# A change to a kernel

A Trainium2 kernel in raw Bass. Each change is traced through the code before it is run; then its result is given, and at the end why.

## The inputs

From the reference program:

~~~python
kernel_name = 'mk_xattn_seq_d1_seqx_r4_4a12cb'
~~~

The reference program's inputs, by name, type and shape:

~~~text
x: float32 [4, 512, 320]
ctx_2048: float32 [4, 512, 512]
fside_Bx4x4_0: float32 [4, 4, 4]
L0_xattn_w_q: float32 [320, 320]
L0_xattn_w_k: float32 [512, 320]
L0_xattn_w_v: float32 [512, 320]
L0_xattn_w_k_ip: float32 [512, 320]
L0_xattn_w_v_ip: float32 [512, 320]
L0_xattn_w_out: float32 [320, 320]
L0_xattn_b_out: float32 [320]
~~~

## The kernel

This version passes the check below. Parts that the changes do not touch are left out, as marked.

~~~python
import concourse.bass as bass
from concourse import mybir
from contextlib import ExitStack
def cross_attention_kernel(
    nc: bass.Bass,
    x: bass.AP,
    x_t: bass.AP,
    ctx_t: bass.AP,
    ctx_ip_t: bass.AP,
    bbox: bass.AP,
    w_q: bass.AP,
    w_k: bass.AP,
    w_v: bass.AP,
    w_k_ip: bass.AP,
    w_v_ip: bass.AP,
    w_out: bass.AP,
    b_out: bass.AP,
    grid: bass.AP,
    eye: bass.AP,
    out: bass.AP,
):
    fp32 = mybir.dt.float32
    bf16 = mybir.dt.bfloat16
    ALU = mybir.AluOpType
    ACT = mybir.ActivationFunctionType
    AX = mybir.AxisListType
    B, S, D = x.shape
    C = ctx_t.shape[1]
    H, DH, NIP = 20, D // 20, 8
    T = ctx_t.shape[2] - NIP
    NEG = -10000.0
    GH = 4
    NG = H // GH
    NT = 4
    QT, KT = S // NT, T // NT
    HT = 128 // DH
    NC = C // 128
    TILES = [(t, min(128, D - 128 * t)) for t in range((D + 127) // 128)]
    ND = len(TILES)
    PAIRS = [(0, 0), (1, 0), (2, 0), (0, 1), (1, 1), (0, 2), (1, 2)]
    SR = DH * len(PAIRS)
    STEPS, SLOTS = NG * NT, GH
    UNITS = STEPS * SLOTS
    LEAD = 6
    SCALE = float(DH) ** -0.5
    PLAN = {
        (0, 1): ("pt", 0), (0, 3): ("q", 0), (1, 1): ("pt", 1), (1, 3): ("k", 0),
        (2, 1): ("mt", 1), (2, 2): ("oip", 0), (2, 3): ("ips", 1), (3, 0): ("oip", 1), (3, 2): ("q", 1),
        (4, 1): ("oip", 2), (4, 3): ("k", 1), (5, 2): ("f", 0), (6, 1): ("mt", 2), (6, 2): ("f", 1),
        (6, 3): ("ips", 2), (7, 1): ("qk", 2), (8, 2): ("f", 2), (9, 1): ("v", 0), (10, 1): ("mt", 3),
        (10, 3): ("ips", 3), (11, 1): ("v", 1), (13, 1): ("v", 2), (14, 1): ("mt", 4),
        (14, 3): ("ips", 4), (15, 1): ("v", 3), (18, 1): ("mt", 0), (18, 3): ("ips", 0),
        (19, 3): ("f", 3),
    }
    FIRST = {(0, 1): ("kip", 0), (3, 3): ("vip", 0), (4, 1): ("ips_first", 0)}
    NEXT = ("q", "k", "qk", "v")
    LAST = ("pt", "oip", "f")
    PROLOGUE = ([("q", 0), ("k", 0), ("q", 1), ("k", 1), ("qk", 2)] + [("v", i) for i in range(NT)]
                + [("mt", 0)])
    EPILOGUE = ([("pt", 0), ("pt", 1)] + [("oip", i) for i in range(ND)]
                + [("f", i) for i in range(NT)])
    PROJ = [("q", 0), ("k", 0), ("q", 1), ("k", 1), ("qk", 2)]
    NP = len(PROJ)
    PROJ_OF = [(0, 1), (2, 3), (4,)]
    def plan(has_last, has_next):
        def kept(task):
            if task[0] in NEXT or task in (("mt", 0), ("ips", 0)):
                return has_next
            return has_last or task[0] not in LAST
        kept_tasks = {at: task for at, task in PLAN.items() if kept(task)}
        if not has_last:
            kept_tasks.update(FIRST)
            kept_tasks[5, 2] = kept_tasks.pop((2, 3))
        return kept_tasks
    def batch_of(task, b):
        if task[0] in NEXT or task in (("mt", 0), ("ips", 0)):
            return b + 1
        return b - 1 if task[0] in LAST else b
    class Turns:
        def __init__(self, tasks, half, odd):
            self.place = {task: n for n, task in enumerate(tasks)}
            self.half, self.odd, self.count = half, odd, len(tasks)
        def has(self, task):
            return task in self.place
        def bank(self, task):
            return (self.place[task] + self.odd) % 2
        def uses(self, task):
            return self.half + (self.place[task] + self.odd) // 2
        def done(self, task):
            return self.half * 2 + self.odd + self.place[task] + 1
    N0 = len(PROLOGUE)
    N1 = len(plan(False, True))
    NB = len(PLAN)
    assert NB % 2 == 0
    def turns(b, has_last, has_next):
        tasks = [plan(has_last, has_next)[at] for at in sorted(plan(has_last, has_next))]
        if not has_last:
            return Turns(tasks, N0 // 2, N0 % 2)
        return Turns(tasks, (N0 + N1) // 2 + (b - 1) * (NB // 2), (N0 + N1) % 2)
    PRO = Turns(PROLOGUE, 0, 0)
    before_end = N0 + N1 + (B - 2) * NB + len(plan(True, False))
    EPI = Turns(EPILOGUE, before_end // 2, before_end % 2)
    ctx = ExitStack()
    with ctx:
        def sb(name, shape, dt=fp32):
            return ctx.enter_context(nc.sbuf_tensor(name, shape, dt))
        def pb(name):
            return ctx.enter_context(nc.psum_tensor(name, [128, 512], fp32))
        def sem(name):
            return ctx.enter_context(nc.semaphore(name))
# ... lines 111 to 121 left out
        qst = sb("qst", [128, H, S], bf16)
        kst = sb("kst", [128, H, T], bf16)
# ... lines 124 to 129 left out
        P = sb("P", [KT, 2, GH, S])
        og = sb("og", [128, 2, S])
        num = sb("num", [128, ND, S])
        den = sb("den", [128, ND, S])
        oT = sb("oT", [128, ND, S])
        xres = sb("xres", [128, NT, D])
        ob = sb("ob", [128, NT, D])
        cipT = sb("cipT", [128, NC, B * NIP])
        kipr = sb("kipr", [128, ND, B * NIP])
        kipp = sb("kipp", [128, 3, ND, B * NIP], bf16)
        kipst = sb("kipst", [SR, H, B * NIP], bf16)
# ... lines 141 to 143 left out
        ips = sb("ips", [128, NT, H * NIP])
# ... lines 145 to 151 left out
        anyin = sb("anyin", [128, B * NT])
        mask = sb("mask", [128, B, NT, NIP])
        parts_d = nc.dram_tensor("parts_scratch", [NP, 3, 128, S], bf16, kind="Internal").ap()
        kip_d = nc.dram_tensor("kip_scratch", [3, ND, 128, B * NIP], bf16, kind="Internal").ap()
        vip_d = nc.dram_tensor("vip_scratch", [B * NIP, D], fp32, kind="Internal").ap()
        og_d = nc.dram_tensor("og_scratch", [NG, GH, 2, DH, S], fp32, kind="Internal").ap()
        st_bank = [pb(f"st_bank{i}") for i in range(2)]
        mx_bank = [pb(f"mx_bank{i}") for i in range(2)]
        pv_bank = [pb(f"pv_bank{i}") for i in range(2)]
# ... lines 161 to 165 left out
        zeroed_v, zeroed_p, idb_made = sem("zeroed_v"), sem("zeroed_p"), sem("idb_made")
        work_done = sem("work_done")
        work_free = [sem(f"work_free{i}") for i in range(2)]
# ... lines 169 to 177 left out
        st_done, exp_done, pv_done = sem("st_done"), sem("exp_done"), sem("pv_done")
        og_made, og_out = sem("og_made"), sem("og_out")
        placed = [sem(f"placed{t}") for t in range(ND)]
        den_inv, normed = sem("den_inv"), sem("normed")
        kip_first, kip_step, kip_parts, kip_out, kip_in = (sem("kip_first"), sem("kip_step"),
                                                           sem("kip_parts"), sem("kip_out"), sem("kip_in"))
        vip_out, vblocks_in, vb_made = sem("vip_out"), sem("vblocks_in"), sem("vb_made")
# ... lines 185 to 192 left out
        def _(sp):
            def load_x(b):
                for t, rows in TILES:
                    sp.dma_start(xT[0:rows, t, :], x_t[b, 128 * t:128 * t + rows]).then_inc(x_in, 16)
            def load_ctx(b):
                sp.dma_start(cT[:, :, :], ctx_t[b].rearrange("(c p) n -> p c n", p=128)).then_inc(c_in, 16)
            def store_parts(i, b):
                sp.wait_ge(parts_made, NP * b + i + 1)
                if not (isinstance(b, int) and b == 0):
                    sp.wait_ge(stacked[i // 2], 16 * 2 * len(PAIRS) * b)
                sp.dma_start(parts_d[i].rearrange("i r s -> r i s"), parts[:, i]).then_inc(parts_out[i], 16)
            def fill_stacks(t, b, units_done):
                for i in PROJ_OF[t]:
                    sp.wait_ge(parts_out[i], 16 * (b + 1))
                if units_done is None:
                    sp.wait_ge(zeroed_v, 6)
                else:
                    sp.wait_ge(st_done, units_done)
                rows = TILES[t][1]
                for kind, stack, width in ((0, qst, S), (1, kst, T)):
                    tile, r = (2 * t + kind, 0) if rows == 128 else (NP - 1, kind * rows)
                    for slot, pair in enumerate(PAIRS):
                        sp.dma_start(
                            stack[slot * DH:(slot + 1) * DH, t * HT:t * HT + rows // DH, :],
                            parts_d[tile, pair[kind], r:r + rows, 0:width].rearrange("(h d) s -> d h s", d=DH),
                        ).then_inc(stacked[t], 16)
            def put_maxima(n, g, tn):
                sp.wait_ge(work_free[tn.bank(("mt", g))], tn.uses(("mt", g)) + 1)
                for i in range(3):
                    sp.dma_start(qst[SR + i:SR + i + 1, g * GH:(g + 1) * GH, :].rearrange("o h s -> o (h s)"),
                                 mT[i * GH * NT:(i + 1) * GH * NT, :]).then_inc(m_rows, 16)
            def place_output(b, g, tn=None):
                n = NG * b + g
                sp.wait_ge(og_made, n + 1)
                if g == 0 and tn.has(("oip", 2)):
                    sp.wait_ge(work_free[tn.bank(("oip", 2))], tn.uses(("oip", 2)) + 1)
                sp.dma_start(og_d[g].rearrange("j c d s -> (j c d) s"), og[:, g % 2]).then_inc(og_out, 16)
                sp.wait_ge(og_out, 16 * (n + 1))
                t, r = g // 2, (g % 2) * GH * DH
                for c, dst in ((0, num), (1, den)):
                    for j in range(1):
                        sp.dma_start(dst[r:r + GH * DH, t, :], og_d[g, :, c]).then_inc(placed[t], 16)
            def load_residual(b):
                sp.dma_start(xres[:, :, :], x[b].rearrange("(n p) d -> p n d", p=QT)).then_inc(xres_in, 16)
            def store_output(b, i, tn):
                sp.wait_ge(work_free[tn.bank(("f", i))], tn.uses(("f", i)) + 1)
                sp.dma_start(out[b, i * QT:(i + 1) * QT], ob[:, i]).then_inc(stored, 16)
            def store_image_prompt(tn):
                sp.wait_ge(kip_parts, 1)
                for i in range(3):
                    for t, rows in TILES:
                        sp.dma_start(kip_d[i, t, 0:rows], kipp[0:rows, i, t]).then_inc(kip_out, 16)
                sp.wait_ge(kip_out, 16 * 3 * ND)
                for slot, pair in enumerate(PAIRS):
                    for t, rows in TILES:
                        sp.dma_start(kipst[slot * DH:(slot + 1) * DH, t * HT:t * HT + rows // DH, :],
                                     kip_d[pair[1], t, 0:rows].rearrange("(h d) m -> d h m", d=DH)).then_inc(kip_in, 16)
                sp.wait_ge(work_free[tn.bank(("vip", 0))], tn.uses(("vip", 0)) + 1)
                sp.dma_start(vip_d, vips[:, :]).then_inc(vip_out, 16)
            def lay_blocks():
                sp.wait_ge(vip_out, 16)
                sp.wait_ge(zeroed_p, 2)
                for h in range(H):
                    t, r = h // HT, h % (2 * HT) * NIP
                    sp.dma_start(vblocks[r:r + NIP, :, t, h % HT * DH:(h % HT + 1) * DH],
                                 vip_d.rearrange("(b k) c -> k b c", k=NIP)[:, :, h * DH:(h + 1) * DH]).then_inc(vblocks_in, 16)
            def iteration(b, has_last, has_next):
                tn = turns(b, has_last, has_next)
                for s in range(STEPS):
                    if s == 0 and has_last:
                        place_output(b - 1, NG - 1)
                    if s == 1 and has_last:
                        store_parts(4, b)
                        fill_stacks(2, b, UNITS * b)
                    if s == 1 and not has_last:
                        store_image_prompt(tn)
                    if s % 4 == 3 and (has_next or s < STEPS - 1):
                        put_maxima(0, (s + 1) // 4 % NG, tn)
                    if s == 4:
                        if not has_last:
                            lay_blocks()
                    if s == 4 and has_next:
                        store_parts(0, b + 1)
                        store_parts(1, b + 1)
                    if s == 10 and has_last:
                        for i in range(NT - 1):
                            store_output(b - 1, i, tn)
                    if s == 8 and has_next:
                        store_parts(2, b + 1)
                        store_parts(3, b + 1)
                        fill_stacks(0, b + 1, UNITS * b + 32)
                    if s == 8 and has_next and not (isinstance(b, int) and b == B - 2):
                        sp.wait_ge(work_done, tn.done(("qk", 2)))
                        load_x(b + 2)
                    if s % 4 == 2 and s > 4:
                        place_output(b, s // 4 - 1, tn)
                    if s == 16 and has_next:
                        fill_stacks(1, b + 1, UNITS * b + 64)
                        if not (isinstance(b, int) and b == B - 2):
                            sp.wait_ge(work_done, tn.done(("v", NT - 1)))
                            load_ctx(b + 2)
                if has_last:
                    store_output(b - 1, NT - 1, tn)
                load_residual(b)
            load_x(0)
            sp.dma_start(wq[:, 0:2, :], w_q[0:256].rearrange("(t p) d -> p t d", p=128)).then_inc(wq_in, 16)
            sp.dma_start(wq[0:TILES[-1][1], ND - 1, :], w_q[256:D]).then_inc(wq_in, 16)
            load_ctx(0)
            sp.dma_start(idf[:, :], eye).then_inc(eye_in, 16)
# ... lines 302 to 305 left out
            for i in range(2, NP):
                store_parts(i, 0)
            fill_stacks(1, 0, None)
            fill_stacks(2, 0, None)
            sp.wait_ge(work_done, PRO.done(("v", NT - 1)))
            put_maxima(0, 0, PRO)
            load_x(1)
            load_ctx(1)
            for t, rows in TILES:
                sp.dma_start(wo[0:rows, t, :], w_out[128 * t:128 * t + rows]).then_inc(wo_in, 16)
            sp.dma_start(bias[:, :], b_out.unsqueeze(0).broadcast_to([128, D])).then_inc(bias_in, 16)
            iteration(0, False, True)
            for b in range(1, B - 1):
                iteration(b, True, True)
            iteration(B - 1, True, False)
            place_output(B - 1, NG - 1)
            for i in range(NT):
                store_output(B - 1, i, EPI)
            sp.wait_ge(stored, 16 * NT * B)
            for t in range(ND):
                sp.wait_ge(stacked[t], 16 * 2 * len(PAIRS) * B)
        @block.tensor
        def _(pe):
            def taken(task, tn):
                pe.wait_ge(work_free[tn.bank(task)], tn.uses(task) + 1)
            def task(which, b, tn):
                kind, i = which
# ... lines 333 to 359 left out
                elif kind == "mt":
                    pe.wait_ge(m_parts, NG * b + i + 1)
                    last = nc.tensor.transpose(bank[:, :].bitcast(bf16)[0:3 * GH * NT, 0:128], mparts[:, :], idb[:, :])
                elif kind in ("ips", "ips_first"):
                    if kind == "ips_first":
                        pe.wait_ge(kip_in, 16 * ND * len(PAIRS))
                    for n in range(NT):
                        for j in range(GH):
                            h = i * GH + j
# ... lines 369 to 372 left out
                elif kind == "pt":
                    pe.wait_ge(ip_probs, b + 1)
                    cols = min(128, H * NIP - 128 * i)
                    for n in range(NT):
# ... lines 377 to 406 left out
            def st(b, s, j):
                g, kt = s // NT, s % NT
                h = g * GH + j
                i = UNITS * b + s * SLOTS + j
                if kt == 0 and j == 0:
                    pe.wait_ge(m_rows, 48 * (NG * b + g + 1))
                if not (isinstance(i, int) and i < 2):
                    pe.wait_ge(exp_done, i - 1)
                nc.tensor.matmul(st_bank[j % 2][0:KT, :], kst[:, h, kt * KT:(kt + 1) * KT], qst[:, h, :],
                                 start=True, stop=True).then_inc(st_done, 1)
            def mx(b, u, j):
                g, n = u // NT, u % NT
                h = g * GH + j
                i = UNITS * b + u * SLOTS + j
                if n == 0 and j == 0 and g % 2 == 0:
                    pe.wait_ge(stacked[g // 2], 16 * 2 * len(PAIRS) * (b + 1))
                if not (isinstance(i, int) and i < 2):
                    pe.wait_ge(mx_read, i - 1)
                nc.tensor.matmul(mx_bank[j % 2][:, 0:T], qst[0:SR, h, n * QT:(n + 1) * QT], kst[0:SR, h, :],
                                 start=True, stop=True).then_inc(mx_done, 1)
# ... lines 427 to 438 left out
            def iteration(b, has_last, has_next):
                tn = turns(b, has_last, has_next)
                tasks = plan(has_last, has_next)
                for s in range(STEPS):
                    for j in range(SLOTS):
                        st(b, s, j)
                        u = s + LEAD
                        if u < STEPS:
                            mx(b, u, j)
                        elif has_next:
                            mx(b + 1, u - STEPS, j)
                        if (s, j) in tasks:
                            which = tasks[s, j]
                            task(which, batch_of(which, b), tn)
                        if j == 1 and s > 0:
                            pv(b, s - 1)
                pv(b, STEPS - 1)
            pe.wait_ge(zeroed_v, 4)
            pe.wait_ge(wq_in, 32)
            for which in PROLOGUE:
                if which == ("k", 0):
                    pe.wait_ge(wk_in, 16)
                if which == ("v", 0):
                    pe.wait_ge(wv_in, 16)
                if which[0] == "v":
                    for j in range(SLOTS):
                        mx(0, which[1], j)
                if which == ("mt", 0):
                    pe.wait_ge(idb_made, 1)
                task(which, 0, PRO)
            pe.wait_ge(wo_in, 16 * ND)
            for u in range(NT, LEAD):
                for j in range(SLOTS):
# ... lines 472 to 480 left out
            def copy_out(dst, src, which, tn):
                nc.scalar.activation(dst, src, ACT.Copy).then_inc(work_free[tn.bank(which)], 1)
            def task(which, b, tn):
                kind, i = which
                if kind in ("oip", "f"):
                    return
                bank = work[tn.bank(which)]
                act.wait_ge(work_done, tn.done(which))
                if which in PROJ:
                    n = PROJ.index(which)
                    if not (isinstance(b, int) and b == 0):
                        act.wait_ge(parts_out[n], 16 * b)
                    nc.scalar.activation(parts[:, n, 0, :], bank[:, :], ACT.Copy).then_inc(first_part, 1)
                elif kind == "v":
                    if i == 0 and not (isinstance(b, int) and b == 0):
                        act.wait_ge(values_made, NG * b)
                    copy_out(vst[:, i, :], bank[0:KT, 0:D], which, tn)
                elif kind == "mt":
                    n = NG * b + i
                    if not (isinstance(n, int) and n == 0):
                        act.wait_ge(m_rows, 48 * n)
                    copy_out(mT[:, :], bank[:, :].bitcast(bf16)[0:3 * GH * NT, 0:128], which, tn)
                elif kind in ("ips", "ips_first"):
                    if not (isinstance(b, int) and b == 0):
                        act.wait_ge(ip_masked, b)
                    nc.scalar.activation(ips[:, :, i * GH * NIP:(i + 1) * GH * NIP],
                                         bank[:, 0:NT * GH * NIP].rearrange("p (n c) -> p n c", n=NT),
                                         ACT.Copy, scale=SCALE).then_inc(work_free[tn.bank(which)], 1)
                elif kind == "pt":
                    cols = min(128, H * NIP - 128 * i)
                    copy_out(pT[0:cols, i, :], bank[0:cols, :], which, tn)
                elif kind == "kip":
                    for t, rows in TILES:
                        nc.scalar.activation(kipp[0:rows, 0, t], bank[0:rows, t * B * NIP:(t + 1) * B * NIP],
                                             ACT.Copy).then_inc(kip_first, 1)
                elif kind == "vip":
                    copy_out(vips[:, :], bank[0:B * NIP, 0:D], which, tn)
            def exp(b, s, j):
                i = UNITS * b + s * SLOTS + j
                act.wait_ge(st_done, i + 1)
                step = STEPS * b + s
                if j == 0 and not (isinstance(step, int) and step < 2):
                    act.wait_ge(pv_done, step - 1)
                nc.scalar.activation(P[:, s % 2, j, :], st_bank[j % 2][0:KT, :], ACT.Exp,
                                     scale=SCALE).then_inc(exp_done, 1)
            def take_output(b, g):
                n = NG * b + g
                act.wait_ge(pv_done, NT * (n + 1))
                earlier = n - {0: 1, 1: 3}.get(g, 2)
                if not (isinstance(earlier, int) and earlier < 0):
                    act.wait_ge(og_out, 16 * (earlier + 1))
                nc.scalar.activation(og[:, g % 2, :], pv_bank[g % 2][:, :], ACT.Copy).then_inc(og_made, 1)
            def iteration(b, has_last, has_next):
                tn = turns(b, has_last, has_next)
                tasks = plan(has_last, has_next)
                for s in range(STEPS):
                    for j in range(SLOTS):
                        exp(b, s, j)
                        if (s, j) in tasks:
                            which = tasks[s, j]
                            task(which, batch_of(which, b), tn)
                        if j == 2 and s > 0 and s % NT == 0:
                            take_output(b, s // NT - 1)
                        if (s, j) == (1, 2) and not has_last:
                            act.wait_ge(work_done, tn.done(("kip", 0)))
                            act.dma_start(wip[:, :, :], w_v_ip.rearrange("(c p) d -> p c d", p=128)).then_inc(wip_in, 16)
                        if (s, j) == (17, 0):
                            act.wait_ge(ip_shifted, b + 1)
                            nc.scalar.activation(ipp[:, :, :], ipp[:, :, :], ACT.Exp).then_inc(ip_exp, 1)
                take_output(b, NG - 1)
# ... lines 551 to 565 left out
        def _(dve):
            def task(which, b, tn):
                kind, i = which
                if kind not in ("q", "k", "qk", "oip", "f", "kip"):
                    return
                bank = work[tn.bank(which)]
                free = work_free[tn.bank(which)]
                if which in PROJ:
                    p = PROJ.index(which)
                    n = NP * b + p
                    dve.wait_ge(first_part, n + 1)
                    if not (isinstance(n, int) and n < 2):
                        dve.wait_ge(parts_made, n if p == 0 else n - 1)
                    nc.vector.tensor_tensor(resid[:, p % 2, :], bank[:, :], parts[:, p, 0, :],
                                            ALU.subtract).then_inc(free, 1)
                    dve.wait_ge(free, tn.uses(which) + 1)
                    nc.vector.tensor_copy(parts[:, p, 1, :], resid[:, p % 2, :]).then_inc(second_part, 1)
                elif kind == "oip":
                    rows = TILES[i][1]
                    dve.wait_ge(work_done, tn.done(which))
                    dve.wait_ge(normed, ND * b + i + 1)
                    nc.vector.tensor_tensor(oT[0:rows, i, :], bank[0:rows, :], num[0:rows, i, :],
                                            ALU.add).then_inc(free, 1)
                elif kind == "f":
                    dve.wait_ge(work_done, tn.done(which))
                    if i == 0:
                        dve.wait_ge(res_made, b + 1)
                        if not (isinstance(b, int) and b == 0):
                            dve.wait_ge(stored, 16 * NT * b)
                    nc.vector.tensor_tensor(ob[:, i, :], bank[:, 0:D], xres[:, i, :], ALU.add).then_inc(free, 1)
                elif kind == "kip":
                    w = B * NIP
                    dve.wait_ge(kip_first, ND)
                    for t, rows in TILES:
                        nc.vector.tensor_tensor(kipr[0:rows, t], bank[0:rows, t * w:(t + 1) * w],
                                                kipp[0:rows, 0, t], ALU.subtract).then_inc(kip_step, 1)
                    dve.wait_ge(kip_step, ND)
                    for t, rows in TILES:
                        nc.vector.tensor_copy(kipp[0:rows, 1, t], kipr[0:rows, t]).then_inc(kip_step, 1)
                    dve.wait_ge(kip_step, 2 * ND)
                    for t, rows in TILES:
                        last = nc.vector.tensor_tensor(kipp[0:rows, 2, t], kipr[0:rows, t], kipp[0:rows, 1, t], ALU.subtract)
                        if t < ND - 1:
                            last.then_inc(kip_step, 1)
                    last.then_inc(kip_parts, 1)
                    dve.wait_ge(kip_parts, 1)
                    nc.vector.memset(kipr[0:1, 0, 0:1], 0.0).then_inc(free, 1)
            def row_max(b, u, j):
                n = u % NT
                i = UNITS * b + u * SLOTS + j
                dve.wait_ge(mx_done, i + 1)
                nc.vector.tensor_reduce(mrow[:, j * NT + n:j * NT + n + 1], mx_bank[j % 2][:, 0:T],
                                        axis=AX.X, op=ALU.max).then_inc(mx_read, 1)
            def cut_maxima(b, g):
                n = NG * b + g
                w = GH * NT
                dve.wait_ge(mx_read, UNITS * b + (g + 1) * NT * SLOTS)
                nc.vector.tensor_scalar(mparts[:, 0:w], mrow[:, :], -1.0, None, ALU.mult).then_inc(m_step, 1)
                dve.wait_ge(m_step, 3 * n + 1)
                nc.vector.scalar_tensor_tensor(out=mres[:, :], in0=mrow[:, :], scalar=-1.0, in1=mparts[:, 0:w],
                                               op0=ALU.mult, op1=ALU.subtract).then_inc(m_step, 1)
                dve.wait_ge(m_step, 3 * n + 2)
                nc.vector.tensor_copy(mparts[:, w:2 * w], mres[:, :]).then_inc(m_step, 1)
                dve.wait_ge(m_step, 3 * n + 3)
                nc.vector.tensor_tensor(mparts[:, 2 * w:3 * w], mres[:, :], mparts[:, w:2 * w],
                                        ALU.subtract).then_inc(m_parts, 1)
            def invert_den(b, t, n):
                rows = TILES[t][1]
                if n == 0:
                    dve.wait_ge(placed[t], (b + 1) * (64 if t < 2 else 32))
                part = den[0:rows, t, n * QT:(n + 1) * QT]
                nc.vector.reciprocal(part, part).then_inc(den_inv, 1)
            def iteration(b, has_last, has_next):
                tn = turns(b, has_last, has_next)
                tasks = plan(has_last, has_next)
                for s in range(STEPS):
                    for j in range(SLOTS):
                        u = s + LEAD
                        if u < STEPS:
                            row_max(b, u, j)
                        elif has_next:
                            row_max(b + 1, u - STEPS, j)
                        if j == SLOTS - 1 and s % NT == 1:
                            if u < STEPS:
                                cut_maxima(b, u // NT)
                            elif has_next:
                                cut_maxima(b + 1, u // NT - NG)
                        if (s, j) in tasks:
                            which = tasks[s, j]
                            task(which, batch_of(which, b), tn)
                        if j == 0 and s in (1, 2) and has_last:
                            invert_den(b - 1, 2, 2 * s - 2)
                            invert_den(b - 1, 2, 2 * s - 1)
                        if j == 2 and s in (11, 12):
                            invert_den(b, 0, 2 * s - 22)
                            invert_den(b, 0, 2 * s - 21)
                        if (s, j) == (16, 0):
                            dve.wait_ge(ip_masked, b + 1)
                            nc.vector.tensor_reduce(ipmax[:, :], ipp[:, :, :].rearrange("p n (h k) -> p (n h) k", k=NIP),
                                                    axis=AX.X, op=ALU.max).then_inc(ip_max, 1)
                        if s == 19:
                            invert_den(b, 1, j)
                        if (s, j) == (18, 0):
                            dve.wait_ge(ip_exp, b + 1)
                            nc.vector.tensor_reduce(ipden[:, :], ipp[:, :, :].rearrange("p n (h k) -> p (n h) k", k=NIP),
                                                    axis=AX.X, op=ALU.add).then_inc(ip_step, 1)
                            dve.wait_ge(ip_step, b + 1)
                            nc.vector.reciprocal(ipden[:, :], ipden[:, :]).then_inc(ip_inv, 1)
            for padded in (xT, wq, wo, oT):
                nc.vector.memset(padded[TILES[-1][1]:128, ND - 1, :], 0.0).then_inc(zeroed_v, 1)
            nc.vector.memset(qst[96:128, :, :].rearrange("p h s -> p (h s)"), 0.0).then_inc(zeroed_v, 1)
            nc.vector.memset(kst[96:128, :, :].rearrange("p h s -> p (h s)"), 1.0).then_inc(zeroed_v, 1)
            for which in PROLOGUE:
                if which[0] == "v":
                    for j in range(SLOTS):
                        row_max(0, which[1], j)
                if which == ("v", 0):
                    dve.wait_ge(eye_in, 16)
                    nc.vector.tensor_copy(idb[:, :], idf[:, :]).then_inc(idb_made, 1)
                if which == ("mt", 0):
                    cut_maxima(0, 0)
# ... lines 687 to 705 left out
            mask_rows = mask[:, :, :, :].rearrange("p b n k -> p (b n) k")
            nc.vector.tensor_scalar(mask_rows[:, :, 4:8], inside, 1.0, -NEG, ALU.subtract, ALU.mult).then_inc(mask_made, 1)
            dve.wait_ge(box_step, 4 * B + 4)
            nc.vector.tensor_scalar(mask_rows[:, :, 0:4], anyin[:, :].unsqueeze(2).broadcast_to([128, B * NT, 4]),
                                    NEG, None, ALU.mult).then_inc(mask_made, 1)
            iteration(0, False, True)
            for b in range(1, B - 1):
                iteration(b, True, True)
            iteration(B - 1, True, False)
            for n in range(NT):
                invert_den(B - 1, 2, n)
            for which in EPILOGUE:
                task(which, B - 1, EPI)
        @block.gpsimd
        def _(pool):
            def cut(p, b, tn):
                n = NP * b + p
                pool.wait_ge(second_part, n + 1)
                if not (isinstance(b, int) and b == 0):
                    pool.wait_ge(parts_out[p], 16 * b)
                nc.gpsimd.tensor_tensor(out=parts[:, p, 2, :], in0=resid[:, p % 2, :], in1=parts[:, p, 1, :],
                                        op=ALU.subtract).then_inc(parts_made, 1)
            def lay_values(b, g, tn):
                if g == 0:
                    for i in (NT - 2, NT - 1):
                        pool.wait_ge(work_free[tn.bank(("v", i))], tn.uses(("v", i)) + 1)
                if not (isinstance(b, int) and b == 0):
                    pool.wait_ge(pv_done, STEPS * (b - 1) + NT * (g + 1))
                nc.gpsimd.tensor_copy(
                    vaug[:, :, g * GH:(g + 1) * GH, 0:DH],
                    vst[:, :, g * GH * DH:(g + 1) * GH * DH].rearrange("p n (h d) -> p n h d", d=DH)).then_inc(values_made, 1)
            def normalise(b, t):
                rows = TILES[t][1]
                pool.wait_ge(den_inv, NT * (ND * b + t + 1))
                nc.gpsimd.tensor_tensor(out=num[0:rows, t], in0=num[0:rows, t], in1=den[0:rows, t],
                                        op=ALU.mult).then_inc(normed, 1)
            def add_bias(b):
                pool.wait_ge(xres_in, 16 * (b + 1))
                nc.gpsimd.tensor_tensor(out=xres[:, :, :], in0=xres[:, :, :],
                                        in1=bias[:, :].unsqueeze(1).broadcast_to([128, NT, D]),
                                        op=ALU.add).then_inc(res_made, 1)
            heads = ipp[:, :, :].rearrange("p n (h k) -> p (n h) k", k=NIP)
            def mask_scores(b, tn):
                pool.wait_ge(work_free[tn.bank(("ips", 4))], tn.uses(("ips", 4)) + 1)
                if tn.has(("pt", 1)):
                    pool.wait_ge(work_done, tn.done(("pt", 1)))
                for n in range(NT):
                    last = nc.gpsimd.tensor_tensor(
                        out=ipp[:, n].rearrange("p (h k) -> p h k", k=NIP),
                        in0=ips[:, n].rearrange("p (h k) -> p h k", k=NIP),
                        in1=mask[:, b, n, :].unsqueeze(1).broadcast_to([128, H, NIP]), op=ALU.add)
                last.then_inc(ip_masked, 1)
            def shift(b):
                pool.wait_ge(ip_max, b + 1)
                nc.gpsimd.tensor_tensor(out=heads, in0=heads, in1=ipmax[:, :].unsqueeze(2).broadcast_to([128, NT * H, NIP]),
                                        op=ALU.subtract).then_inc(ip_shifted, 1)
            def probabilities(b):
                pool.wait_ge(ip_inv, b + 1)
                nc.gpsimd.tensor_tensor(out=heads, in0=heads, in1=ipden[:, :].unsqueeze(2).broadcast_to([128, NT * H, NIP]),
                                        op=ALU.mult).then_inc(ip_probs, 1)
            def lay_ip_values(b, tn):
                if isinstance(b, int) and b == 0:
                    pool.wait_ge(vblocks_in, 16 * H)
                if tn.has(("oip", 2)):
                    pool.wait_ge(work_done, tn.done(("oip", 2)))
                nc.gpsimd.tensor_copy(vb[:, :, :], vblocks[:, b, :, :]).then_inc(vb_made, 1)
            def iteration(b, has_last, has_next):
                tn = turns(b, has_last, has_next)
                if has_last:
                    lay_values(b, NG - 1, None)
                    normalise(b - 1, 2)
                    add_bias(b - 1)
                if has_next:
                    for p in range(NP):
                        cut(p, b + 1, tn)
                normalise(b, 0)
                lay_ip_values(b, tn)
                mask_scores(b, tn)
                if has_next:
                    for g in range(3):
                        lay_values(b + 1, g, tn)
                shift(b)
                if has_next:
                    lay_values(b + 1, 3, tn)
                probabilities(b)
                normalise(b, 1)
            nc.gpsimd.memset(vblocks[:, :, :, :].rearrange("p b t c -> p (b t c)"), 0.0).then_inc(zeroed_p, 1)
            nc.gpsimd.memset(pT[:, 1, :], 0.0).then_inc(zeroed_p, 1)
            pool.wait_ge(zeroed_p, 2)
            nc.gpsimd.memset(vaug[:, :, :, :].rearrange("p n h c -> p (n h c)"), 1.0).then_inc(zeroed_p, 1)
            pool.wait_ge(zeroed_p, 3)
            for p in range(NP):
                cut(p, 0, PRO)
            for g in range(NG):
                lay_values(0, g, PRO)
            pool.wait_ge(bias_in, 16)
            pool.wait_ge(mask_made, 2)
            iteration(0, False, True)
            for b in range(1, B - 1):
# ... lines 805 to 808 left out
_INS = ['fside_Bx4x4_0', 'L0_xattn_w_q', 'L0_xattn_w_k', 'L0_xattn_w_v',
        'L0_xattn_w_k_ip', 'L0_xattn_w_v_ip', 'L0_xattn_w_out', 'L0_xattn_b_out']
def kernel(**inputs):
# ... lines 812 to 817 left out
    def give(name, a):
        arrays[name] = a
        args.append(nc.dram_tensor(name, a.shape, _mybir.dt.from_np(a.dtype), kind="ExternalInput").ap())
# ... lines 821 to 830 left out
    def line(n):
        c = _np.arange(n, dtype=_np.float32) * (_np.float32(1) / _np.float32(n - 1))
        c[-1] = 1
        return c
# ... lines 835 to 839 left out
    args.append(nc.dram_tensor("out_0_dram", shape, _mybir.dt.float32, kind="ExternalOutput").ap())
# ... lines 841 to 844 left out
~~~

## The check

Each version is built for the chip and then run in the instruction-level simulator with its race detector on. The run must end, and the outputs must be finite and agree with the reference within bounds. A version can fail by a data race, a semaphore race, a deadlock, NaN or inf, wrong values, a read of memory that it has not written, or a refusal by the build. The simulator fills memory that was never written with NaN and refuses most reads of bytes that still belong to an earlier tile.

## Change 1, to the kernel above

~~~diff
--- before.py
+++ after.py
@@ -44,15 +44,15 @@
     LEAD = 6
     SCALE = float(DH) ** -0.5
     PLAN = {
-        (0, 1): ("pt", 0), (0, 3): ("q", 0), (1, 1): ("pt", 1), (1, 3): ("k", 0),
-        (2, 1): ("mt", 1), (2, 2): ("oip", 0), (2, 3): ("ips", 1), (3, 0): ("oip", 1), (3, 2): ("q", 1),
-        (4, 1): ("oip", 2), (4, 3): ("k", 1), (5, 2): ("f", 0), (6, 1): ("mt", 2), (6, 2): ("f", 1),
-        (6, 3): ("ips", 2), (7, 1): ("qk", 2), (8, 2): ("f", 2), (9, 1): ("v", 0), (10, 1): ("mt", 3),
-        (10, 3): ("ips", 3), (11, 1): ("v", 1), (13, 1): ("v", 2), (14, 1): ("mt", 4),
-        (14, 3): ("ips", 4), (15, 1): ("v", 3), (18, 1): ("mt", 0), (18, 3): ("ips", 0),
-        (19, 3): ("f", 3),
+        (0, 3): ("q", 0), (1, 1): ("pt", 0), (1, 3): ("k", 0), (2, 1): ("mt", 1), (2, 3): ("ips", 1),
+        (3, 1): ("q", 1), (4, 1): ("pt", 1), (4, 3): ("k", 1), (5, 1): ("oip", 0), (6, 1): ("mt", 2),
+        (6, 3): ("ips", 2), (7, 1): ("qk", 2), (7, 3): ("oip", 1), (8, 2): ("oip", 2),
+        (9, 1): ("v", 0), (10, 1): ("mt", 3), (10, 2): ("f", 0), (10, 3): ("ips", 3),
+        (11, 1): ("v", 1), (12, 2): ("f", 1), (13, 1): ("v", 2), (14, 1): ("mt", 4),
+        (14, 3): ("ips", 4), (15, 1): ("v", 3), (16, 1): ("f", 2), (18, 1): ("mt", 0),
+        (18, 3): ("ips", 0), (19, 3): ("f", 3),
     }
-    FIRST = {(0, 1): ("kip", 0), (3, 3): ("vip", 0), (4, 1): ("ips_first", 0)}
+    FIRST = {(0, 1): ("kip", 0), (3, 3): ("vip", 0), (5, 1): ("ips_first", 0)}
     NEXT = ("q", "k", "qk", "v")
     LAST = ("pt", "oip", "f")
     PROLOGUE = ([("q", 0), ("k", 0), ("q", 1), ("k", 1), ("qk", 2)] + [("v", i) for i in range(NT)]
@@ -70,7 +70,7 @@
         kept_tasks = {at: task for at, task in PLAN.items() if kept(task)}
         if not has_last:
             kept_tasks.update(FIRST)
-            kept_tasks[5, 2] = kept_tasks.pop((2, 3))
+            kept_tasks[5, 3] = kept_tasks.pop((2, 3))
         return kept_tasks
     def batch_of(task, b):
         if task[0] in NEXT or task in (("mt", 0), ("ips", 0)):
@@ -131,6 +131,7 @@
         og = sb("og", [128, 2, S])
         num = sb("num", [128, ND, S])
         den = sb("den", [128, ND, S])
+        denc = sb("denc", [128, 2, GH * S // 128])
         oT = sb("oT", [128, ND, S])
         xres = sb("xres", [128, NT, D])
         ob = sb("ob", [128, NT, D])
@@ -152,8 +153,9 @@
         anyin = sb("anyin", [128, B * NT])
         mask = sb("mask", [128, B, NT, NIP])
         parts_d = nc.dram_tensor("parts_scratch", [NP, 3, 128, S], bf16, kind="Internal").ap()
-        kip_d = nc.dram_tensor("kip_scratch", [3, ND, 128, B * NIP], bf16, kind="Internal").ap()
+        kip_d = nc.dram_tensor("kip_scratch", [3, D, B * NIP], bf16, kind="Internal").ap()
         vip_d = nc.dram_tensor("vip_scratch", [B * NIP, D], fp32, kind="Internal").ap()
+        den_d = nc.dram_tensor("den_scratch", [NG, GH, S], fp32, kind="Internal").ap()
         og_d = nc.dram_tensor("og_scratch", [NG, GH, 2, DH, S], fp32, kind="Internal").ap()
         st_bank = [pb(f"st_bank{i}") for i in range(2)]
         mx_bank = [pb(f"mx_bank{i}") for i in range(2)]
@@ -178,7 +180,7 @@
         st_done, exp_done, pv_done = sem("st_done"), sem("exp_done"), sem("pv_done")
         og_made, og_out = sem("og_made"), sem("og_out")
         placed = [sem(f"placed{t}") for t in range(ND)]
-        den_inv, normed = sem("den_inv"), sem("normed")
+        den_in, den_inv, den_out, normed = sem("den_in"), sem("den_inv"), sem("den_out"), sem("normed")
         kip_first, kip_step, kip_parts, kip_out, kip_in = (sem("kip_first"), sem("kip_step"),
                                                            sem("kip_parts"), sem("kip_out"), sem("kip_in"))
         vip_out, vblocks_in, vb_made = sem("vip_out"), sem("vblocks_in"), sem("vb_made")
@@ -205,7 +207,7 @@
                 for i in PROJ_OF[t]:
                     sp.wait_ge(parts_out[i], 16 * (b + 1))
                 if units_done is None:
-                    sp.wait_ge(zeroed_v, 6)
+                    sp.wait_ge(zeroed_p, 2)
                 else:
                     sp.wait_ge(st_done, units_done)
                 rows = TILES[t][1]
@@ -229,9 +231,16 @@
                 sp.dma_start(og_d[g].rearrange("j c d s -> (j c d) s"), og[:, g % 2]).then_inc(og_out, 16)
                 sp.wait_ge(og_out, 16 * (n + 1))
                 t, r = g // 2, (g % 2) * GH * DH
-                for c, dst in ((0, num), (1, den)):
-                    for j in range(1):
-                        sp.dma_start(dst[r:r + GH * DH, t, :], og_d[g, :, c]).then_inc(placed[t], 16)
+                sp.dma_start(denc[:, g % 2, :], og_d[g, :, 1, 0].rearrange("j (r w) -> j r w", r=128 // GH)).then_inc(den_in, 16)
+                sp.dma_start(num[r:r + GH * DH, t, :], og_d[g, :, 0]).then_inc(placed[t], 16)
+            def spread_den(b, g):
+                n = NG * b + g
+                t, r = g // 2, (g % 2) * GH * DH
+                sp.wait_ge(den_inv, n + 1)
+                sp.dma_start(den_d[g].rearrange("j (r w) -> j r w", r=128 // GH), denc[:, g % 2, :]).then_inc(den_out, 16)
+                sp.wait_ge(den_out, 16 * (n + 1))
+                sp.dma_start(den[r:r + GH * DH, t, :],
+                             den_d[g].unsqueeze(1).broadcast_to([GH, DH, S])).then_inc(placed[t], 16)
             def load_residual(b):
                 sp.dma_start(xres[:, :, :], x[b].rearrange("(n p) d -> p n d", p=QT)).then_inc(xres_in, 16)
             def store_output(b, i, tn):
@@ -239,19 +248,18 @@
                 sp.dma_start(out[b, i * QT:(i + 1) * QT], ob[:, i]).then_inc(stored, 16)
             def store_image_prompt(tn):
                 sp.wait_ge(kip_parts, 1)
-                for i in range(3):
-                    for t, rows in TILES:
-                        sp.dma_start(kip_d[i, t, 0:rows], kipp[0:rows, i, t]).then_inc(kip_out, 16)
-                sp.wait_ge(kip_out, 16 * 3 * ND)
+                for t, rows in TILES:
+                    sp.dma_start(kip_d[:, 128 * t:128 * t + rows].rearrange("i r m -> r i m"),
+                                 kipp[0:rows, :, t]).then_inc(kip_out, 16)
+                sp.wait_ge(kip_out, 16 * ND)
                 for slot, pair in enumerate(PAIRS):
-                    for t, rows in TILES:
-                        sp.dma_start(kipst[slot * DH:(slot + 1) * DH, t * HT:t * HT + rows // DH, :],
-                                     kip_d[pair[1], t, 0:rows].rearrange("(h d) m -> d h m", d=DH)).then_inc(kip_in, 16)
+                    sp.dma_start(kipst[slot * DH:(slot + 1) * DH, :, :],
+                                 kip_d[pair[1]].rearrange("(h d) m -> d h m", d=DH)).then_inc(kip_in, 16)
                 sp.wait_ge(work_free[tn.bank(("vip", 0))], tn.uses(("vip", 0)) + 1)
                 sp.dma_start(vip_d, vips[:, :]).then_inc(vip_out, 16)
             def lay_blocks():
                 sp.wait_ge(vip_out, 16)
-                sp.wait_ge(zeroed_p, 2)
+                sp.wait_ge(zeroed_p, 3)
                 for h in range(H):
                     t, r = h // HT, h % (2 * HT) * NIP
                     sp.dma_start(vblocks[r:r + NIP, :, t, h % HT * DH:(h % HT + 1) * DH],
@@ -262,8 +270,11 @@
                     if s == 0 and has_last:
                         place_output(b - 1, NG - 1)
                     if s == 1 and has_last:
-                        store_parts(4, b)
                         fill_stacks(2, b, UNITS * b)
+                    if s == 2 and has_last:
+                        spread_den(b - 1, NG - 1)
+                    if s > 4 and s % 4 == 0:
+                        spread_den(b, s // 4 - 2)
                     if s == 1 and not has_last:
                         store_image_prompt(tn)
                     if s % 4 == 3 and (has_next or s < STEPS - 1):
@@ -274,13 +285,13 @@
                     if s == 4 and has_next:
                         store_parts(0, b + 1)
                         store_parts(1, b + 1)
-                    if s == 10 and has_last:
+                    if s == 17 and has_last:
                         for i in range(NT - 1):
                             store_output(b - 1, i, tn)
                     if s == 8 and has_next:
-                        store_parts(2, b + 1)
-                        store_parts(3, b + 1)
                         fill_stacks(0, b + 1, UNITS * b + 32)
+                        for i in range(2, NP):
+                            store_parts(i, b + 1)
                     if s == 8 and has_next and not (isinstance(b, int) and b == B - 2):
                         sp.wait_ge(work_done, tn.done(("qk", 2)))
                         load_x(b + 2)
@@ -291,6 +302,8 @@
                         if not (isinstance(b, int) and b == B - 2):
                             sp.wait_ge(work_done, tn.done(("v", NT - 1)))
                             load_ctx(b + 2)
+                    if s == STEPS - 1:
+                        spread_den(b, NG - 2)
                 if has_last:
                     store_output(b - 1, NT - 1, tn)
                 load_residual(b)
@@ -306,9 +319,9 @@
             for i in range(2, NP):
                 store_parts(i, 0)
             fill_stacks(1, 0, None)
+            put_maxima(0, 0, PRO)
             fill_stacks(2, 0, None)
             sp.wait_ge(work_done, PRO.done(("v", NT - 1)))
-            put_maxima(0, 0, PRO)
             load_x(1)
             load_ctx(1)
             for t, rows in TILES:
@@ -319,6 +332,7 @@
                 iteration(b, True, True)
             iteration(B - 1, True, False)
             place_output(B - 1, NG - 1)
+            spread_den(B - 1, NG - 1)
             for i in range(NT):
                 store_output(B - 1, i, EPI)
             sp.wait_ge(stored, 16 * NT * B)
@@ -362,7 +376,7 @@
                     last = nc.tensor.transpose(bank[:, :].bitcast(bf16)[0:3 * GH * NT, 0:128], mparts[:, :], idb[:, :])
                 elif kind in ("ips", "ips_first"):
                     if kind == "ips_first":
-                        pe.wait_ge(kip_in, 16 * ND * len(PAIRS))
+                        pe.wait_ge(kip_in, 16 * len(PAIRS))
                     for n in range(NT):
                         for j in range(GH):
                             h = i * GH + j
@@ -460,9 +474,10 @@
                     pe.wait_ge(wk_in, 16)
                 if which == ("v", 0):
                     pe.wait_ge(wv_in, 16)
-                if which[0] == "v":
-                    for j in range(SLOTS):
-                        mx(0, which[1], j)
+                if which[0] == "v" and which[1] >= 2:
+                    for u in (2 * which[1] - 4, 2 * which[1] - 3):
+                        for j in range(SLOTS):
+                            mx(0, u, j)
                 if which == ("mt", 0):
                     pe.wait_ge(idb_made, 1)
                 task(which, 0, PRO)
@@ -629,12 +644,9 @@
                 dve.wait_ge(m_step, 3 * n + 3)
                 nc.vector.tensor_tensor(mparts[:, 2 * w:3 * w], mres[:, :], mparts[:, w:2 * w],
                                         ALU.subtract).then_inc(m_parts, 1)
-            def invert_den(b, t, n):
-                rows = TILES[t][1]
-                if n == 0:
-                    dve.wait_ge(placed[t], (b + 1) * (64 if t < 2 else 32))
-                part = den[0:rows, t, n * QT:(n + 1) * QT]
-                nc.vector.reciprocal(part, part).then_inc(den_inv, 1)
+            def invert_den(b, g):
+                dve.wait_ge(den_in, 16 * (NG * b + g + 1))
+                nc.vector.reciprocal(denc[:, g % 2, :], denc[:, g % 2, :]).then_inc(den_inv, 1)
             def iteration(b, has_last, has_next):
                 tn = turns(b, has_last, has_next)
                 tasks = plan(has_last, has_next)
@@ -653,18 +665,14 @@
                         if (s, j) in tasks:
                             which = tasks[s, j]
                             task(which, batch_of(which, b), tn)
-                        if j == 0 and s in (1, 2) and has_last:
-                            invert_den(b - 1, 2, 2 * s - 2)
-                            invert_den(b - 1, 2, 2 * s - 1)
-                        if j == 2 and s in (11, 12):
-                            invert_den(b, 0, 2 * s - 22)
-                            invert_den(b, 0, 2 * s - 21)
+                        if (s, j) == (2, 2) and has_last:
+                            invert_den(b - 1, NG - 1)
+                        if s > 4 and (s % NT, j) == (3, 2):
+                            invert_den(b, s // NT - 1)
                         if (s, j) == (16, 0):
                             dve.wait_ge(ip_masked, b + 1)
                             nc.vector.tensor_reduce(ipmax[:, :], ipp[:, :, :].rearrange("p n (h k) -> p (n h) k", k=NIP),
                                                     axis=AX.X, op=ALU.max).then_inc(ip_max, 1)
-                        if s == 19:
-                            invert_den(b, 1, j)
                         if (s, j) == (18, 0):
                             dve.wait_ge(ip_exp, b + 1)
                             nc.vector.tensor_reduce(ipden[:, :], ipp[:, :, :].rearrange("p n (h k) -> p (n h) k", k=NIP),
@@ -673,12 +681,11 @@
                             nc.vector.reciprocal(ipden[:, :], ipden[:, :]).then_inc(ip_inv, 1)
             for padded in (xT, wq, wo, oT):
                 nc.vector.memset(padded[TILES[-1][1]:128, ND - 1, :], 0.0).then_inc(zeroed_v, 1)
-            nc.vector.memset(qst[96:128, :, :].rearrange("p h s -> p (h s)"), 0.0).then_inc(zeroed_v, 1)
-            nc.vector.memset(kst[96:128, :, :].rearrange("p h s -> p (h s)"), 1.0).then_inc(zeroed_v, 1)
             for which in PROLOGUE:
-                if which[0] == "v":
-                    for j in range(SLOTS):
-                        row_max(0, which[1], j)
+                if which[0] == "v" and which[1] >= 2:
+                    for u in (2 * which[1] - 4, 2 * which[1] - 3):
+                        for j in range(SLOTS):
+                            row_max(0, u, j)
                 if which == ("v", 0):
                     dve.wait_ge(eye_in, 16)
                     nc.vector.tensor_copy(idb[:, :], idf[:, :]).then_inc(idb_made, 1)
@@ -712,8 +719,7 @@
             for b in range(1, B - 1):
                 iteration(b, True, True)
             iteration(B - 1, True, False)
-            for n in range(NT):
-                invert_den(B - 1, 2, n)
+            invert_den(B - 1, NG - 1)
             for which in EPILOGUE:
                 task(which, B - 1, EPI)
         @block.gpsimd
@@ -736,7 +742,7 @@
                     vst[:, :, g * GH * DH:(g + 1) * GH * DH].rearrange("p n (h d) -> p n h d", d=DH)).then_inc(values_made, 1)
             def normalise(b, t):
                 rows = TILES[t][1]
-                pool.wait_ge(den_inv, NT * (ND * b + t + 1))
+                pool.wait_ge(placed[t], (b + 1) * (64 if t < 2 else 32))
                 nc.gpsimd.tensor_tensor(out=num[0:rows, t], in0=num[0:rows, t], in1=den[0:rows, t],
                                         op=ALU.mult).then_inc(normed, 1)
             def add_bias(b):
@@ -789,11 +795,16 @@
                     lay_values(b + 1, 3, tn)
                 probabilities(b)
                 normalise(b, 1)
+            pair_of_ones = 1.0 + 0x3F80 / 2.0 ** 23
+            nc.gpsimd.memset(qst[96:128, :, :].rearrange("p h s -> p (h s)").bitcast(fp32), 0.0).then_inc(zeroed_p, 1)
+            nc.gpsimd.memset(kst[96:128, :, :].rearrange("p h s -> p (h s)").bitcast(fp32), pair_of_ones).then_inc(zeroed_p, 1)
+            pool.wait_ge(zeroed_p, 2)
             nc.gpsimd.memset(vblocks[:, :, :, :].rearrange("p b t c -> p (b t c)"), 0.0).then_inc(zeroed_p, 1)
+            pool.wait_ge(zeroed_p, 3)
             nc.gpsimd.memset(pT[:, 1, :], 0.0).then_inc(zeroed_p, 1)
-            pool.wait_ge(zeroed_p, 2)
+            pool.wait_ge(zeroed_p, 4)
             nc.gpsimd.memset(vaug[:, :, :, :].rearrange("p n h c -> p (n h c)"), 1.0).then_inc(zeroed_p, 1)
-            pool.wait_ge(zeroed_p, 3)
+            pool.wait_ge(zeroed_p, 5)
             for p in range(NP):
                 cut(p, 0, PRO)
             for g in range(NG):
~~~

### Trace

1. The hunks in order, without judgement.
 - PLAN, FIRST and the pop target: pt, oip, f and q move; `oip 2` goes from (4,1) to (8,2); `ips_first` goes to (5,1) and ips 1 of the first trip to (5,3). This touches the `work` banks, work_done and work_free.
 - New SBUF `denc` [128, 2, 16]; new DRAM `den_d`; `kip_d` is reshaped to [3, D, B*NIP].
 - New semaphores den_in and den_out.
 - `fill_stacks` waits zeroed_p 2 instead of zeroed_v 6.
 - `place_output` loads denc and num; the new `spread_den` writes den_d, then den.
 - `store_image_prompt`: fewer DMAs. `lay_blocks` waits zeroed_p 3.
 - SP iteration: store_parts 4 moves to s=8, spread_den calls are added, outputs are stored at s=17.
 - Prologue: put_maxima comes before fill_stacks(2); mx and row_max are regrouped.
 - DVE: `invert_den` works on denc, at new places.
 - Pool: `normalise` waits placed; the qst and kst memsets move to Pool as fp32.

2. Plan counts. The new PLAN has 5+5+4+4+4+4+2 = 28 keys, as before, so `assert NB % 2 == 0` holds. The first trip drops 2 pt, 3 oip and 4 f and adds 3, giving N1 = 22. With N0 = 10 the later trips have odd = 0 and half = 16 at b=1. ips_first at (5,1) takes a key whose oip was dropped, and (5,3) is free. No key collides.

3. Memsets moved to Pool. Does anything read qst or kst rows 96..127 before they are written? `sp.wait_ge(zeroed_p, 2)` in fill_stacks covers both memsets. The mx reads follow stacked; the st reads follow m_rows, which SP issues after that wait. The constant 1 + 0x3F80/2^23 has bits 0x3F803F80, two bf16 ones. vblocks is the third increment, and lay_blocks waits 3. These orders close.

4. Image prompt. kip_out receives ND increments of 16 and its wait is 16*ND. kip_in receives 7 increments, and ips_first waits `16 * len(PAIRS)`. kip_d rows 0..319 are all written by tiles of 128, 128 and 64 rows. This closes by count.

5. Prologue regrouping. i=2 issues u=0,1 and i=3 issues u=2,3, in the same order on PE and DVE, so mx_done values match row_max. mt 0 needs 16 units, and all 16 precede it. put_maxima(0,0) now precedes fill_stacks(2); group 0 lies in tile 0, and tile 2's rows 0..111 do not overlap rows 112..114. No dependency on stack 2 appears among u=0..5, since those are groups 0 and 1.

6. denc contents. `og_d[g, :, 1, 0]` is [4, 512], and each head fills 32 partitions of 16 values. That is 2048 elements on both sides, and spread_den inverts the mapping exactly. num and den each add 16 to placed[t] per group: 64 for t<2 and 32 for t=2, which is what `normalise` waits for. The DRAM round trip is held by `sp.wait_ge(den_out, 16 * (n + 1))`, in line with the Trainium skill's DMA page, where a dependent DMA must wait for the first one's completion semaphore. Slot reuse: group 2 is placed at s=14, after the den_out wait for group 0 at s=8. The data path is sound.

7. First trip, b=0. `tn.has(("oip", 2))` is false, so SP at s=6 places group 0 after og_made. DVE at (7,2) runs `invert_den(b, s // NT - 1)`, group 0, with den_in already on its way. SP at s=8 spreads it. Groups 1, 2 and 3 follow at (11,2)/s=12, (15,2)/s=16 and (19,2)/s=19. No circle shows in this trip.

8. Second trip, b=1, SP at s=6: `place_output(b, s // 4 - 1, tn)` has g=0, and the guard `if g == 0 and tn.has(("oip", 2))` is now true. SP waits `work_free[tn.bank(("oip", 2))]` for uses+1. Sorted places: q0 0, pt0 1, k0 2, mt1 3, ips1 4, q1 5, pt1 6, k1 7, oip0 8, mt2 9, ips2 10, qk 11, oip1 12, oip2 13. Hence bank 1, uses = 16 + 6 = 22, and the wait is for 23. Before oip2, that bank has had 16 frees in the earlier trips and 6 in this one (places 1, 3, 5, 7, 9, 11), 22 in all. Only oip2's own free reaches 23.

9. Who gives that free? It is DVE's `nc.vector.tensor_tensor(oT[0:rows, i, :], ...).then_inc(free, 1)`, in the task at (8,2). What stands before it in DVE's program? At (7,2), `if s > 4 and (s % NT, j) == (3, 2): invert_den(b, s // NT - 1)` calls invert_den(1, 0), whose first line is `dve.wait_ge(den_in, 16 * (NG * b + g + 1))`, 16*6 = 96. Can another DMA supply it? den_in rises only in place_output. By then groups 0..3 of b=0 and group 4 (placed at s=0 of b=1) have given 5*16 = 80. The sixth is the denc load of place_output(1, 0), behind the SP wait of step 8. So DVE at (7,2) waits for SP, and SP at s=6 waits for DVE at (8,2). That is a circle.

10. Is an exit possible? SP issues in program order, and the oip wait stands before both the og_d store and the denc load. DVE's wait at (7,2) stands before every instruction of s=8. The PE task code is partly left out, but PE adds nothing to den_in in any printed line, and work_free for oip is given in the printed DVE branch. The ACT task returns at once for `kind in ("oip", "f")`.

11. A second circle, independent of den. PE's `st(1, 8, 0)` has g=2, kt=0 and waits m_rows 48*(5+3) = 384. The puts for g=0 (s=19 of the earlier trip) and g=1 (s=3) bring it to 48*7 = 336. The third comes from `put_maxima(0, 2)` at SP s=7, behind SP's wait at s=6. PE would issue oip2 only at (8,2), after st(8,0), and DVE's oip branch waits work_done for it. In the old PLAN oip2 stood at (4,1), ahead of both (7,2) and (8,0), so the same wait at s=6 could be met.

12. Remaining places. store_parts(4, b+1) at s=8 waits stacked[2], whose fill for b was issued at s=1, and it feeds the next trip's s=1, so its order is kept. store_output at s=17 follows f 2 at (16,1). The oip2 guard still keeps num from being overwritten before it is used. None of these is met before the circle.

13. Weighing. Steps 3 to 7 show no fault in the prologue or first trip. From b=1 the circle of step 9 holds on every schedule, and step 11 holds it shut a second time through PE. The run is expected to stop in the second trip, with SP at s=6, DVE at (7,2) and PE no further than (8,0). The forecast is a deadlock.

Verdict before the run: it deadlocks (chance of passing: 3 in 100).

### Result

The version deadlocked.

~~~text
DeadlockException: Deadlock detected!
simulate(): machine quiescent with 9 timeline(s) still parked — deadlock:
  Core 0: SP waits for ACT, ACT waits for PE, PE waits for SP.
  Core 0: SP is stuck at I-318 (DMACopy, kernel.py:231): work_free1 (Sem117) is 22 and must be >= 23. ACT I-3618 (Activation, kernel.py:497) would add 1, but comes 18 instructions after I-3588, where ACT is stuck; 34 more instructions would add to it.
  Core 0: ACT is stuck at I-3588 (EventSemaphore, just before kernel.py:539): st_done (Sem135) is 112 and must be >= 113. PE I-1659 (Matmult, kernel.py:429) would add 1, but comes 1 instruction after I-1658, where PE is stuck; 207 more instructions would add to it.
  Core 0: PE is stuck at I-1658 (EventSemaphore, just before kernel.py:429): m_rows (Sem134) is 336 and must be >= 384. SP I-323 (DMACopy, kernel.py:224) would add 16, but comes 3 instructions after I-318, where SP is stuck; 38 more instructions would add to it.
  Core 0: DVE is stuck at I-4696 (Reciprocal, kernel.py:649): den_in (Sem143) is 80 and must be >= 96. SP I-320 (DMACopy, kernel.py:234) would add 16, but comes 1 instruction after I-318, where SP is stuck; 14 more instructions would add to it.
  Core 0: PL is stuck at I-5398 (TensorTensor, kernel.py:746): placed0 (Sem140) is 64 and must be >= 128. SP I-321 (DMACopy, kernel.py:235) would add 16, but comes 
~~~

## Trying a fix

Steps 8, 9 and 11 found this: SP parks at 22 of 23 on work_free1, DVE at 80 of 96 on den_in, PE at 336 of 384 on m_rows. Each num tile needs only its own oip; the repair waits for oip 0 at group 0, the others at group 2.

~~~diff
--- before.py
+++ after.py
@@ -227,6 +227,7 @@
                 n = NG * b + g
                 sp.wait_ge(og_made, n + 1)
-                if g == 0 and tn.has(("oip", 2)):
-                    sp.wait_ge(work_free[tn.bank(("oip", 2))], tn.uses(("oip", 2)) + 1)
+                for i in {0: (0,), 2: (1, 2)}.get(g, ()):
+                    if tn.has(("oip", i)):
+                        sp.wait_ge(work_free[tn.bank(("oip", i))], tn.uses(("oip", i)) + 1)
                 sp.dma_start(og_d[g].rearrange("j c d s -> (j c d) s"), og[:, g % 2]).then_inc(og_out, 16)
                 sp.wait_ge(og_out, 16 * (n + 1))
~~~

At s=6 SP needs only oip 0 from (5,1), ahead of DVE's den wait at (7,2) and PE's (8,0). At s=14 it waits for oip 1 and oip 2, from (7,3) and (8,2), before og_d, num or den of tiles 1 and 2 is reused. Group 4 follows in the next trip. Later trips were never reached, so a hazard in the moved f tasks or left-out lines could still show; a pass is likely. Chance of passing: 85 in 100.

The patched version passed the check.

The patch cures the fault: with it all trips end and the check passes; it was not run on a chip. It gives up none of change 1. The wait for oip 2 at `s == 14` is more order than needed, since SP waits at `s == 17` for f tasks that DVE runs after oip 2, before group 4 is placed. The forecast's "SP needs only oip 0" omits `og_made`, which SP also awaits at `s == 6`.

## Why change 1 failed

A wait is unmeetable when the task that would satisfy it needs something that the waiting engine issues only later. The order comes from SP's own program: the guard in `place_output` stands ahead of SP's later loads and puts. Before the change, the place (4,1) put oip 2 ahead of every use of those, so the same guard was harmless. A chip would hang too, since the semaphore waits themselves form the circle; the Trainium skill's hang page lists unsatisfiable waits as a cause.

The trace in hindsight. Step 8 decided it, with steps 9 and 11 closing the two circles, and their counts agree with the message. Its DVE line is step 9's circle. Its SP–ACT–PE loop shares step 11's PE and SP links, but as SP's supplier it names a later ACT activation on that bank; by step 8 the next free there is DVE's for oip 2, which itself waits for PE.

Step 12 was wrong in two places. It ends with "None of these is met before the circle", yet `store_parts(4, b+1)` runs at `s == 8` of the first trip, where `has_next` is true. It also puts the fill of stack 2 for `b` at `s == 1`, which holds only from the second trip on: for `b = 0` the prologue's `fill_stacks(2, 0, None)` issues it. That store blocked nothing, so the verdict is untouched.

Step 10 need not have hedged on left-out code for `den_in`: change 1 adds that semaphore, so every line that names it is in the diff, and only `place_output` raises it. The first run settles that the first trip lets the second begin and that the halt comes there. The patched version shows that the rest of the moved plan, with both circles opened, passes the check.

To carry over. When a plan moves a task later, find every wait on that task's completion in other engines' programs, and check that nothing needed before the task can complete at its new place comes, directly or through other engines, from an instruction that the waiting engine issues after that wait.
